# A change to a kernel

A Trainium2 kernel in raw Bass. Each change is traced through the code before it is run; then its result is given, and at the end why.

## The inputs

From the reference program:

~~~python
kernel_name = 'mk_xattn_seq_d4_seqx_r2_4c1af9'
~~~

The reference program's inputs, by name, type and shape:

~~~text
x: float32 [8, 512, 512]
ctx_2048: float32 [8, 512, 1024]
mask_S_fk1: float32 [512]
mask_S_fk0: float32 [512]
L0_xattn_Wq: float32 [512, 1024]
L0_xattn_Wk: float32 [1024, 1024]
L0_xattn_Wv: float32 [1024, 1024]
L0_xattn_Wo: float32 [1024, 512]
L0_xattn_bo: float32 [512]
L0_xattn_token_indices_A: int32 [2]
L0_xattn_token_indices_B: int32 [2]
L1_xattn_wq: float32 [512, 512]
L1_xattn_wk: float32 [1024, 128]
L1_xattn_wv: float32 [1024, 128]
L1_xattn_wo: float32 [512, 512]
L1_xattn_norm_w: float32 [512]
L2_xattn_wq: float32 [512, 512]
L2_xattn_wk: float32 [1024, 128]
L2_xattn_wv: float32 [1024, 128]
L2_xattn_wo: float32 [512, 512]
L2_xattn_norm_w: float32 [512]
L3_xattn_wq: float32 [512, 512]
L3_xattn_wk: float32 [1024, 128]
L3_xattn_wv: float32 [1024, 128]
L3_xattn_wo: float32 [512, 512]
L3_xattn_norm_w: float32 [512]
~~~

## The kernel

This version passes the check below. Parts that the changes do not touch are left out, as marked.

~~~python
from contextlib import ExitStack
import concourse.bass as bass
from concourse import mybir
P = 128
W = 512
F32 = mybir.dt.float32
F32R = mybir.dt.float32r
I32 = mybir.dt.int32
ALU = mybir.AluOpType
ACT = mybir.ActivationFunctionType
AX = mybir.AxisListType
B = 8
C = 512
CT = 1024
S = 512
INNER0 = 1024
INNER = 512
KV = 128
LAYERS = 3
PROJ = INNER0 + LAYERS * KV
KT = S // P
QT = S // P
CK = C // P
EPS = 1e-5
SUPPRESS = 20.0
DMA = 16
SHIFT = 96
BIAS = 64
def as_f32(ap):
    return ap.bitcast(F32)
def project_context(nc, name, ctx_t, weights, scratch, is_k):
    KC = CT // P
    VP = 3
    WB = PROJ // P if is_k else KT * VP
    NCH = KC // 2
    CHUNK_AT = {2 * j + 1: j for j in range(NCH)}
    with ExitStack() as mem:
        def sb(n, shape, dt):
            return mem.enter_context(nc.sbuf_tensor(f"{name}_{n}", shape, dt))
        def sem(n):
            return mem.enter_context(nc.semaphore(f"{name}_{n}"))
# ... lines 42 to 47 left out
        ps = mem.enter_context(nc.psum_tensor(f"{name}_ps", [P, 2, W], F32))
# ... lines 49 to 54 left out
        stored = [sem(f"stored{i}") for i in range(2)]
        w_rows = weights.rearrange("(k p) n -> p k n", p=P)
        taken = out_lo if is_k else out_hi
        def chunk_view(j):
            return raw[:, j % 2, 0:2 * S].rearrange("p (k s) -> p k s", k=2)
        def width(n):
            return W if is_k or n % VP < 2 else LAYERS * KV
        def raw_count(b, j):
            return b * (DMA * NCH // 2) + DMA * (KC // 2 + j // 2 + 1)
        block = mem.enter_context(nc.Block())
        @block.gpsimd
        def _(pool):
            for credit in (taken, *stored):
                pool.sem_inc(credit, 1)
        @block.sync
        def _(sp):
            def load(b, place, j):
                sp.wait_ge(lo_done, place * NCH + KC + j - 1)
                src = ctx_t[b].rearrange("(k p) s -> p k s", p=P)
                sp.dma_start(chunk_view(j), src[:, 2 * j:2 * j + 2, :]).then_inc(raw_in[j % 2], DMA)
            for k in range(KC):
                if k >= 2:
                    sp.wait_ge(lo_done, k - 1)
                sp.dma_start(raw[:, k % 2, :], w_rows[:, k, :]).then_inc(raw_in[k % 2], DMA)
            for j in range(NCH):
                load(0, 0, j)
            with sp.Fori(0, B // 2) as bb:
                for par in range(2):
                    b = bb * 2 + par
                    for n in range(WB):
                        m = par * WB + n
                        sp.wait_ge(taken, 1 + b * WB + n + 1)
                        if is_k:
                            dst = scratch[b, n].rearrange("c p s -> p c s")
                        else:
                            dst = scratch[b, n // VP][:, (n % VP) * W:(n % VP) * W + width(n)]\
                                .rearrange("p (c s) -> p c s", c=1)
                        src = out[m % 2][:, :, 0:width(n)]
                        sp.dma_start(dst, as_f32(src) if is_k else src).then_inc(stored[m % 2], DMA)
                        if n in CHUNK_AT:
                            load((b + 1) % B, b + 1, CHUNK_AT[n])
            for i in range(2):
                sp.wait_ge(stored[i], 1 + DMA * WB * B // 2)
        @block.scalar
        def _(act):
            def round_chunk(place, par, j):
                act.wait_ge(raw_in[j % 2], raw_count(place, j))
                act.activation(c_hi[par][:, 2 * j:2 * j + 2, :], chunk_view(j), ACT.Copy).then_inc(hi_done, 1)
            for k in range(KC):
                act.wait_ge(raw_in[k % 2], DMA * (k // 2 + 1))
                act.activation(w_hi[:, k, :], raw[:, k % 2, :], ACT.Copy).then_inc(hi_done, 1)
            for j in range(NCH):
                round_chunk(0, 0, j)
            with act.Fori(0, B // 2) as bb:
                for par in range(2):
                    b = bb * 2 + par
                    for n in range(WB):
                        m = par * WB + n
                        w = width(n)
                        act.wait_ge(block_done, b * WB + n + 1)
                        act.wait_ge(stored[m % 2], 1 + bb * (DMA * WB) + DMA * (m // 2))
                        act.activation(out[m % 2][:, 0, 0:w], ps[:, m % 2, 0:w], ACT.Copy).then_inc(out_hi, 1)
                        if n in CHUNK_AT:
                            round_chunk(b + 1, 1 - par, CHUNK_AT[n])
        @block.vector
        def _(dve):
            def rest_chunk(place, par, j):
                dve.wait_ge(hi_done, place * NCH + KC + j + 1)
                dve.tensor_tensor(c_lo[par][:, 2 * j:2 * j + 2, :], chunk_view(j),
                                  as_f32(c_hi[par][:, 2 * j:2 * j + 2, :]), ALU.subtract).then_inc(lo_done, 1)
            for k in range(KC):
                dve.wait_ge(hi_done, k + 1)
                dve.tensor_tensor(w_lo[:, k, :], raw[:, k % 2, :], as_f32(w_hi[:, k, :]), ALU.subtract)\
                    .then_inc(lo_done, 1)
            for j in range(NCH):
                rest_chunk(0, 0, j)
            with dve.Fori(0, B // 2) as bb:
                for par in range(2):
                    b = bb * 2 + par
                    for n in range(WB):
                        m = par * WB + n
                        if is_k:
                            dve.wait_ge(out_hi, b * WB + n + 1)
                            dve.tensor_tensor(out[m % 2][:, 1, :], ps[:, m % 2, :], as_f32(out[m % 2][:, 0, :]),
                                              ALU.subtract).then_inc(out_lo, 1)
                        if n in CHUNK_AT:
                            rest_chunk(b + 1, 1 - par, CHUNK_AT[n])
        @block.tensor
        def _(pe):
            with pe.Fori(0, B // 2) as bb:
                for par in range(2):
                    b = bb * 2 + par
                    pe.wait_ge(lo_done, (b + 1) * NCH + KC)
                    for n in range(WB):
                        m = par * WB + n
                        if par == 0 and n < 2:
                            pe.wait_ge(taken, 1 + b * WB)
                        else:
                            pe.wait_ge(taken, 1 + b * WB + n - 1)
                        for k in range(KC):
                            if is_k:
                                pairs = [(w, c[par][:, k, :]) for w, c in ((w_hi, c_hi), (w_hi, c_lo), (w_lo, c_hi))]
                                pairs = [(w[:, k, n * P:(n + 1) * P], c) for w, c in pairs]
                            else:
                                t, c0 = n // VP, (n % VP) * W
                                pairs = [(c[par][:, k, t * P:(t + 1) * P], w[:, k, c0:c0 + width(n)])
                                         for c, w in ((c_hi, w_hi), (c_hi, w_lo), (c_lo, w_hi))]
                            for i, (stationary, moving) in enumerate(pairs):
                                last = pe.matmul(ps[:, m % 2, 0:width(n)], stationary, moving,
                                                 start=(k == 0 and i == 0), stop=(k == KC - 1 and i == 2))
                        last.then_inc(block_done, 1)
class Kind:
    def __init__(self, layers, inner, head, shared_kv):
        self.layers = layers
        self.d = head
        self.T = inner // P
        self.H = P // head
        self.shared = shared_kv
        self.PASS = 4 * head // P
        self.NS = self.H // 2 * KT
        self.M = self.H * QT
        self.KHEADS = 1 if shared_kv else self.H
        assert self.M == 2 * self.NS and self.T % RING == 0
RING = 4
AHEAD = 3
def attention_layers(nc, name, kind, x_in, x_out, k_scratch, v_scratch, wq, wo, norm_w=None, bias=None):
    L, d, T, H, NS, M, PASS = kind.layers, kind.d, kind.T, kind.H, kind.NS, kind.M, kind.PASS
    N = L * B
    has_norm = norm_w is not None
    scale = d ** -0.5
    UT = T // RING
    PV = 2 * KT
    SPLIT_AT = T - AHEAD
    RS = 4 if kind.shared else 1
    RES = 4 if kind.shared else 2
    UR = CK // RES
    XT = CK if has_norm else CK // 2
    XC = CK // XT
    SQ = 2 * CK - 1
    with ExitStack() as mem:
        def sb(n, shape, dt):
            return mem.enter_context(nc.sbuf_tensor(f"{name}_{n}", shape, dt))
        def sem(n):
            return mem.enter_context(nc.semaphore(f"{name}_{n}"))
# ... lines 199 to 202 left out
        x_hi = sb("x_hi", [P, CK, S], F32R)
        x_lo = sb("x_lo", [P, CK, S], F32R)
        x_raw = sb("x_raw", [P, XT, S], F32)
# ... lines 206 to 213 left out
        probs = sb("probs", [P, NS, 2, S], F32)
        stage = sb("stage", [P, 2, S], F32)
# ... lines 216 to 218 left out
        ones = sb("ones", [P, P if has_norm else d], F32)
        if has_norm:
            w_raw = sb("w_raw", [P, 1, 4 * W], F32)
            qf = sb("qf", [P, S], F32)
            inv = sb("inv", [P, S], F32)
            sq = sb("sq", [P, 2, S], F32)
            ms = sb("ms", [P, 2, S], F32)
            nw = sb("nw", [P, CK], F32)
        else:
# ... lines 228 to 237 left out
        ps = mem.enter_context(nc.psum_tensor(f"{name}_ps", [P, 8, W], F32))
        MAXB, OUTB, DENB = (4, 5), 6, 7
        TURNB, QB, SUMB = 4, 5, 5
        OB = (4, 5, 2, 3)
# ... lines 242 to 251 left out
        x_in_s = sem("x_in")
        x_hi_done = sem("x_hi_done")
        x_split = sem("x_split")
        sq_step = sem("sq_step")
# ... lines 256 to 258 left out
        q_proj = sem("q_proj")
# ... lines 260 to 269 left out
        scored = sem("scored")
        exped = sem("exped")
        pv = sem("pv")
        recip_done = sem("recip_done")
        normed = sem("normed")
        o_hi = sem("o_hi")
        o_lo = sem("o_lo")
# ... lines 277 to 279 left out
        stored = [sem(f"stored{i}") for i in range(RES)]
        def bank(i):
            return ps[:, i, :]
        def k_head(h):
            return 0 if kind.shared else h
        def rows(p):
            return SHIFT if p == PASS - 1 else P
        def place(it, t):
            return (it + 1, t - T) if t >= T else (it, t)
        def ring_count(it, t):
            return it * UT + t // RING + 1
        WCH = 2 * T * P * CK // (4 * W)
        HALF = WCH // 2
        def chunk(w, c):
            src = w.rearrange("(k p) n -> p k n", p=P)
            n = src.shape[1] // HALF
            return src[:, (c % HALF) * n:(c % HALF + 1) * n, :]
        def raw_chunk(c, slot):
            n = (CK if c < HALF else T) // HALF
            return w_raw[:, slot, :].rearrange("p (k n) -> p k n", k=n), range((c % HALF) * n, (c % HALF + 1) * n)
# ... lines 300 to 302 left out
        def _(sp):
            def load_k(it, t, n=None):
                s = t % RING
                b, l = (0, 0) if n is None else (n % B, n // B)
                for i, part in enumerate((0, 1, 0)):
                    at = (i * d) % P
                    dst = as_f32(k_ops[at:at + d, s, :, (i * d) // P, :])
                    if kind.shared:
                        src = k_scratch[b, INNER0 // P + l, part][t * d:(t + 1) * d, :]
                        src = src.rearrange("(h p) s -> p h s", h=1)
                    else:
                        src = k_scratch[b, t, part].rearrange("(h p) s -> p h s", h=H)
                    sp.dma_start(dst, src).then_inc(k_in[s], DMA)
            def load_q(it, t):
                s = t % RING
                sp.wait_ge(q_lo, it * T + t + 1)
                for h in range(H):
                    for i, part in enumerate((qn_hi, qn_hi, qn_lo)):
                        at = (i * d) % P
                        sp.dma_start(as_f32(q_ops[at:at + d, s, h, (i * d) // P, :]),
                                     as_f32(part[h * d:(h + 1) * d, :])).then_inc(q_in[s], DMA)
            def load_v(t, n=None):
                b, l = (0, 0) if n is None else (n % B, n // B)
                src = v_scratch[b].rearrange("k p n -> p k n")
                if kind.shared:
                    sp.dma_start(v[:, :, :], src[:, :, bass.ds(INNER0 + l * KV, KV)]).then_inc(v_in, DMA)
                else:
                    sp.dma_start(v[:, :, :], src[:, :, t * P:(t + 1) * P]).then_inc(v_in, DMA)
            def load_x(b, c):
                src = x_in[b].rearrange("(k p) s -> p k s", p=P)[:, c * XT:(c + 1) * XT, :]
                sp.dma_start(x_raw[:, :, :], src).then_inc(x_in_s, DMA)
# ... lines 334 to 368 left out
            with sp.Fori(0, N) as it:
                nxt = (it + 1) % N
                for t in range(T):
# ... lines 372 to 389 left out
                    if t == SPLIT_AT:
                        for c in range(1, XC):
                            sp.wait_ge(x_split, (it + 1) * XC + c)
                            load_x(nxt % B, c)
                    if t == T - 1:
                        src = x_in[it % B]
                        sp.wait_ge(added, 1 + it * CK)
                        if not has_norm:
                            sp.wait_ge(x_split, (it + 2) * XC)
                        for o in range(RS):
                            sp.dma_start(x_res[:, o, :], src[o * P:(o + 1) * P, :]).then_inc(res_in[o], DMA)
                    if not kind.shared:
                        sp.wait_ge(pv, 1 + (it * T + t + 1) * PV)
                        load_v((t + 1) % T, it if t + 1 < T else nxt)
                    if t < T - 1:
                        load_q(it_q, t_q)
                if kind.shared:
                    sp.wait_ge(pv, 1 + (it + 1) * (T * PV))
                    load_v(0, nxt)
                for o in range(CK):
                    sp.wait_ge(added, 1 + it * CK + o + 1)
                    sp.dma_start(x_out[it % B][o * P:(o + 1) * P, :], results[:, o % RES, :])                        .then_inc(stored[o % RES], DMA)
                    if o + RS < CK:
                        sp.dma_start(x_res[:, (o + RS) % RS, :],
# ... lines 414 to 416 left out
            for i in range(RES):
                sp.wait_ge(stored[i], 1 + N * UR * DMA)
            sp.wait_ge(x_in_s, (N + 1) * XC * DMA)
            for t in range(AHEAD):
                sp.wait_ge(k_in[t], ring_count(N, t) * (3 * DMA))
# ... lines 422 to 424 left out
        def _(pool):
            for credit in (scored, pv, added, normed, *stored):
                pool.sem_inc(credit, 1)
            pool.memset(ident[:, :], 0.0).then_inc(consts, 1)
            pool.wait_ge(consts, 1)
            pool.affine_select(out=ident[:, :], in_=ident[:, :], compare_op=ALU.not_equal, fill=1.0, base=0,
                               pattern=[[-1, P]], channel_multiplier=1).then_inc(consts, 1)
            if not has_norm:
                pool.iota(key_no_i, pattern=[[1, S]], base=0, channel_multiplier=0).then_inc(consts, 1)
            def split_x(n):
                for c in range(XC):
                    pool.wait_ge(x_hi_done, n * XC + c + 1)
                    for k in range(XT):
                        last = pool.tensor_tensor(x_lo[:, c * XT + k, :], x_raw[:, k, :],
                                                  as_f32(x_hi[:, c * XT + k, :]), ALU.subtract)
                    last.then_inc(x_split, 1)
            def squares(n):
                pool.wait_ge(x_in_s, (n + 1) * DMA)
                first = n * SQ
                pool.tensor_tensor(sq[:, 0, :], x_raw[:, 0, :], x_raw[:, 0, :], ALU.mult).then_inc(sq_step, 1)
                for k in range(1, CK):
                    pool.tensor_tensor(sq[:, 1, :], x_raw[:, k, :], x_raw[:, k, :], ALU.mult).then_inc(sq_step, 1)
                    pool.wait_ge(sq_step, first + 2 * k)
                    pool.tensor_tensor(sq[:, 0, :], sq[:, 0, :], sq[:, 1, :], ALU.add).then_inc(sq_step, 1)
                    if k < CK - 1:
                        pool.wait_ge(sq_step, first + 2 * k + 1)
            def rest_q(it, t):
                if has_norm:
                    pool.wait_ge(q_hi, it * T + t + 1)
                    pool.tensor_tensor(qn_lo[:, :], qf[:, :], as_f32(qn_hi[:, :]), ALU.subtract).then_inc(q_lo, 1)
            def rest_output(it, t):
                pool.wait_ge(o_hi, it * T + t + 1)
                pool.tensor_tensor(a_lo[:, t, :], stage[:, t % 2, :], as_f32(a_hi[:, t, :]), ALU.subtract)\
                    .then_inc(o_lo, 1)
            if has_norm:
                squares(0)
            split_x(0)
            for t in range(AHEAD):
                rest_q(0, t)
            with pool.Fori(0, N) as it:
                for t in range(T):
                    if t > 0:
                        rest_output(it, t - 1)
                    if t == SPLIT_AT:
                        split_x(it + 1)
                    if t == T - 1:
                        rest_output(it, t)
                    rest_q(*place(it, t + AHEAD))
                    if has_norm and t == SPLIT_AT - 1:
                        squares(it + 1)
        @block.scalar
        def _(act):
            def round_chunk(c, slot, count, l=0):
                act.wait_ge(w_in[slot], count * DMA)
                raw, ks = raw_chunk(c, slot)
                if c < HALF and has_norm:
                    act.wait_ge(nw_in, (l + 1) * DMA)
                for i, k in enumerate(ks):
                    if c < HALF and has_norm:
                        ins = act.activation(wq_hi[:, k, :], raw[:, i, :], ACT.Copy, scale=nw[:, k:k + 1])
                    else:
                        ins = act.activation((wq_hi if c < HALF else wo_hi)[:, k, :], raw[:, i, :], ACT.Copy)
                ins.then_inc(w_rounded, 1)
            def round_x(n, c):
                act.wait_ge(x_in_s, (n * XC + c + 1) * DMA)
                act.activation(x_hi[:, c * XT:(c + 1) * XT, :], x_raw[:, :, :], ACT.Copy).then_inc(x_hi_done, 1)
            def inv_rms(n):
                act.wait_ge(ms_step, 2 * (n + 1))
                act.activation(inv[:, :], ms[:, 1, :], ACT.Sqrt, scale=scale * scale).then_inc(inv_done, 1)
            def round_q(it, t, first=False):
                if has_norm:
                    act.wait_ge(q_taken, it * T + t + 1)
                else:
                    act.wait_ge(q_proj, it * T + t + 1)
                if not first:
                    it_p, t_p = (it, t - 1) if t > 0 else (it - 1, T - 1)
                    act.wait_ge(q_in[t_p % RING], ring_count(it_p, t_p) * (3 * H * DMA))
                if has_norm:
                    act.activation(qn_hi[:, :], qf[:, :], ACT.Copy).then_inc(q_hi, 1)
                else:
                    act.activation(qn_hi[:, :], bank(QB), ACT.Copy, scale=scale).then_inc(q_hi, 1)
            def shift(it, t):
                act.wait_ge(turned, it * T + t + 1)
                for h in range(H):
                    ins = act.activation(q_ops[SHIFT:SHIFT + 1, t % RING, h, PASS - 1, :],
                                         ps[32 * h:32 * h + 1, TURNB, :], ACT.Copy)
                ins.then_inc(shifted, 1)
            def round_output(it, t):
                act.wait_ge(normed, 1 + it * T + t + 1)
                act.activation(a_hi[:, t, :], stage[:, t % 2, :], ACT.Copy).then_inc(o_hi, 1)
            if has_norm:
                round_x(0, 0)
                round_chunk(0, 0, 1)
                inv_rms(0)
            else:
                for c in range(WCH):
                    round_chunk(c, c % 2, c // 2 + 1)
                    if c < XC:
                        round_x(0, c)
            for t in range(AHEAD):
                round_q(0, t, first=(t == 0))
            shift(0, 0)
            with act.Fori(0, N) as it:
                for t in range(T):
                    for s in range(NS):
                        act.wait_ge(scored, 1 + (it * T + t) * NS + s + 1)
                        act.activation(probs[:, s], ps[:, 2 * (s % 2):2 * (s % 2) + 2, :], ACT.Exp)\
                            .then_inc(exped, 1)
                        if t == SPLIT_AT and s % 2 == 1 and s // 2 < XC:
                            round_x(it + 1, s // 2)
                        if t > 0 and s == NS // 2:
                            round_output(it, t - 1)
                        if has_norm and t == 0 and s == NS // 2:
                            with act.If(it % B == 0):
# ... lines 539 to 542 left out
                    shift(*place(it, t + 1))
                    if has_norm and t == SPLIT_AT:
                        inv_rms(it + 1)
                    round_q(*place(it, t + AHEAD))
                    if t == T - 1:
                        round_output(it, t)
        @block.vector
        def _(dve):
            dve.memset(max_cols[:, :], 0.0).then_inc(consts_v, 1)
            dve.memset(ones[:, :], 1.0).then_inc(consts_v, 1)
            dve.memset(as_f32(q_ops[X0:P, :, :, PASS - 1, :]), 0.0).then_inc(consts_v, 1)
            dve.memset(as_f32(k_ops[X0:P, :, :, PASS - 1, :]), 0.0).then_inc(consts_v, 1)
            dve.wait_ge(consts_v, 4)
            dve.memset(as_f32(k_ops[SHIFT:SHIFT + 1, :, :, PASS - 1, :]), 1.0).then_inc(consts_v, 1)
            if not has_norm:
                dve.wait_ge(rows_in, 5 * DMA)
                dve.wait_ge(consts, 3)
                step = [0]
                def then(ins):
                    step[0] += 1
                    ins.then_inc(brow_step, 1)
                    dve.wait_ge(brow_step, step[0])
# ... lines 565 to 580 left out
            def rest_chunk(c, slot, count):
                dve.wait_ge(w_rounded, count)
                raw, ks = raw_chunk(c, slot)
                hi, lo = (wq_hi, wq_lo) if c < HALF else (wo_hi, wo_lo)
                for i, k in enumerate(ks):
                    if c < HALF and has_norm:
                        ins = dve.scalar_tensor_tensor(out=lo[:, k, :], in0=raw[:, i, :], scalar=nw[:, k:k + 1],
                                                       in1=as_f32(hi[:, k, :]), op0=ALU.mult, op1=ALU.subtract)
                    else:
                        ins = dve.tensor_tensor(lo[:, k, :], raw[:, i, :], as_f32(hi[:, k, :]), ALU.subtract)
                ins.then_inc(w_split, 1)
            def mean_square(n):
                dve.wait_ge(ssum_done, n + 1)
                dve.tensor_scalar(ms[:, 0, :], bank(SUMB), 1.0 / C, EPS, ALU.mult, ALU.add).then_inc(ms_step, 1)
                dve.wait_ge(ms_step, 2 * n + 1)
                dve.reciprocal(ms[:, 1, :], ms[:, 0, :]).then_inc(ms_step, 1)
            def take_q(it, t, first=False):
                if has_norm:
                    dve.wait_ge(q_proj, it * T + t + 1)
                    if not first:
                        dve.wait_ge(q_lo, it * T + t)
                    dve.wait_ge(inv_done, it + 1)
                    dve.tensor_tensor(qf[:, :], bank(QB), inv[:, :], ALU.mult).then_inc(q_taken, 1)
                else:
                    dve.wait_ge(q_hi, it * T + t + 1)
                    dve.scalar_tensor_tensor(out=qn_lo[:, :], in0=bank(QB), scalar=scale, in1=as_f32(qn_hi[:, :]),
                                             op0=ALU.mult, op1=ALU.subtract).then_inc(q_lo, 1)
            def reduce_max(it, t, n):
                dve.wait_ge(smax, (it * T + t) * M + n + 1)
                col = n % QT + 32 * (n // QT)
                dve.tensor_reduce(max_cols[:, col:col + 1], bank(MAXB[n % 2]),
                                  AX.X, ALU.max, negate=True).then_inc(reduced, 1)
            if has_norm:
                rest_chunk(0, 0, 1)
                mean_square(0)
            else:
                for c in range(WCH):
                    rest_chunk(c, c % 2, c + 1)
            for t in range(AHEAD):
                take_q(0, t, first=(t == 0))
            for n in range(M):
                reduce_max(0, 0, n)
            with dve.Fori(0, N) as it:
                for t in range(T):
                    for n in range(M):
                        reduce_max(*place(it, t + 1), n)
                        if has_norm and t == SPLIT_AT and n == NS:
                            mean_square(it + 1)
                        if has_norm and t == 0 and n == M // 2:
                            with dve.If(it % B == 0):
                                rest_chunk(1, 0, 2 * (it // B) + 2)
                        if has_norm and t == SPLIT_AT and n == M // 2 + 2:
                            with dve.If(it % B == B - 1):
                                rest_chunk(0, 0, 2 * (it // B) + 3)
                    dve.wait_ge(pv, 1 + (it * T + t + 1) * PV)
                    if t < 2:
                        if not has_norm:
                            dve.wait_ge(stored[t], 1 + it * (2 * DMA))
                    else:
                        dve.wait_ge(o_lo, it * T + t - 1)
                    dve.reciprocal(stage[:, t % 2, :], bank(DENB)).then_inc(recip_done, 1)
                    take_q(*place(it, t + AHEAD))
                    dve.wait_ge(recip_done, it * T + t + 1)
                    dve.tensor_tensor(stage[:, t % 2, :], bank(OUTB), stage[:, t % 2, :], ALU.mult).then_inc(normed, 1)
                for o in range(CK):
                    dve.wait_ge(o_proj, it * CK + o + 1)
                    dve.wait_ge(res_in[o % RS], (it * (CK // RS) + o // RS + 1) * DMA)
                    dve.wait_ge(stored[o % RES], 1 + it * (UR * DMA) + o // RES * DMA)
                    if has_norm:
                        ins = dve.tensor_tensor(results[:, o % RES, :], bank(OB[o]), x_res[:, o % RS, :], ALU.add)
# ... lines 651 to 656 left out
        def _(pe):
            bank_q = q_taken if has_norm else q_lo
            def sum_squares(n):
                pe.wait_ge(sq_step, (n + 1) * SQ)
                pe.matmul(bank(SUMB), ones[:, :], sq[:, 0, :], start=True, stop=True).then_inc(ssum_done, 1)
            def project_q(it, t, first=False):
                if t == 0:
                    pe.wait_ge(x_split, (it + 1) * XC)
                if t == 0 and has_norm:
                    pe.wait_ge(ms_step, 2 * it + 1)
                    if not first:
                        pe.wait_ge(w_split, 2 * (it // B) + 1)
                for k in range(CK):
                    for i, (w, x) in enumerate(((wq_hi, x_hi), (wq_hi, x_lo), (wq_lo, x_hi))):
                        last = pe.matmul(bank(QB), w[:, k, t * P:(t + 1) * P], x[:, k, :],
                                         start=(k == 0 and i == 0), stop=(k == CK - 1 and i == 2))
                last.then_inc(q_proj, 1)
            def maxima(it, t, n):
                s = t % RING
                if n == 0:
                    pe.wait_ge(k_in[s], ring_count(it, t) * (3 * DMA))
                    pe.wait_ge(q_in[s], ring_count(it, t) * (3 * H * DMA))
                elif n >= 2:
                    pe.wait_ge(reduced, (it * T + t) * M + n - 1)
                h, q = n // QT, n % QT
                for p in range(PASS):
                    last = pe.matmul(bank(MAXB[n % 2]), q_ops[0:rows(p), s, h, p, q * P:(q + 1) * P],
                                     k_ops[0:rows(p), s, k_head(h), p, :], start=(p == 0), stop=(p == PASS - 1))
                last.then_inc(smax, 1)
            def turn(it, t):
                pe.wait_ge(reduced, (it * T + t + 1) * M)
                for q in range(QT):
                    last = pe.transpose(ps[:, TURNB, q * P:(q + 1) * P], max_cols[:, q:q + P], ident[:, :])
                last.then_inc(turned, 1)
            def scores(it, t, n):
                s, kt, hp = t % RING, n // (H // 2), n % (H // 2)
                if n == 0:
                    pe.wait_ge(shifted, it * T + t + 1)
                if n >= 2:
                    pe.wait_ge(exped, (it * T + t) * NS + n - 1)
                for j in range(2):
                    h = 2 * hp + j
                    for p in range(PASS):
                        last = pe.matmul(bank(2 * (n % 2) + j), k_ops[:, s, k_head(h), p, kt * P:(kt + 1) * P],
                                         q_ops[:, s, h, p, :], start=(p == 0), stop=(p == PASS - 1))
                last.then_inc(scored, 1)
            def outputs(it, t, kt, part):
                if kt == 0 and part == 0:
                    if kind.shared:
                        if t == 0:
                            pe.wait_ge(v_in, (it + 1) * DMA)
                    else:
                        pe.wait_ge(v_in, (it * T + t + 1) * DMA)
                    pe.wait_ge(normed, 1 + it * T + t)
                pe.wait_ge(exped, (it * T + t) * NS + (kt + 1) * (H // 2))
                for h in range(H):
                    rhs = probs[:, kt * (H // 2) + h // 2, h % 2, :]
                    c0 = (t if kind.shared else h) * d
                    lhs = v[:, kt, c0:c0 + d] if part == 0 else ones[:, 0:d]
                    last = pe.matmul(ps[h * d:(h + 1) * d, OUTB if part == 0 else DENB, :], lhs, rhs,
                                     start=(kt == 0), stop=(kt == KT - 1), skip_group_check=True)
                last.then_inc(pv, 1)
            def project_out(o, tiles):
                for t in tiles:
                    for i, (w, a) in enumerate(((wo_hi, a_hi), (wo_hi, a_lo), (wo_lo, a_hi))):
                        last = pe.matmul(bank(OB[o]), w[:, t, o * P:(o + 1) * P], a[:, t, :],
                                         start=(t == 0 and i == 0), stop=(t == T - 1 and i == 2))
                if T - 1 in tiles:
                    last.then_inc(o_proj, 1)
            pe.wait_ge(consts, 2)
            pe.wait_ge(consts_v, 5)
# ... lines 728 to 737 left out
            for n in range(M):
                if n == 1:
                    pe.wait_ge(bank_q, AHEAD)
                maxima(0, 0, n)
            turn(0, 0)
            with pe.Fori(0, N) as it:
                for t in range(T):
                    pieces = [(kt, part) for kt in range(KT) for part in range(2)]
                    for n in range(H // 2):
                        if t == 0 and n == 1:
                            pe.wait_ge(added, 1 + it * CK)
                        scores(it, t, n)
                    if t == 0 and H == 2:
                        pe.wait_ge(added, 1 + it * CK)
                    for r in range(NS):
                        maxima(*place(it, t + 1), 2 * r)
                        if r == 0:
                            pe.wait_ge(bank_q, it * T + t + AHEAD)
                        summing = has_norm and t == SPLIT_AT and r == NS // 2
                        if summing:
# ... lines 758 to 760 left out
                            maxima(*place(it, t + 1), 2 * r + 1)
                        if H // 2 + r < NS:
                            scores(it, t, H // 2 + r)
                        upto = min((r + 1) * (PV // NS) if H == 2 else r, PV - 1)
                        while PV - len(pieces) < upto:
                            outputs(it, t, *pieces.pop(0))
                        if summing:
                            pe.wait_ge(ms_step, 2 * it + 3)
                            maxima(*place(it, t + 1), 2 * r + 1)
                    turn(*place(it, t + 1))
                    for piece in pieces:
                        outputs(it, t, *piece)
                    project_q(*place(it, t + AHEAD))
                if has_norm:
                    pe.wait_ge(w_split, 2 * (it // B) + 2)
                pe.wait_ge(o_lo, (it + 1) * T - 1)
                pe.wait_ge(shifted, (it + 1) * T + 1)
                project_out(0, range(T - 1))
                pe.wait_ge(bank_q, (it + 1) * T + AHEAD)
                project_out(1, range(T - 1))
                pe.wait_ge(o_lo, (it + 1) * T)
                project_out(0, [T - 1])
                project_out(1, [T - 1])
                pe.wait_ge(exped, (it + 1) * (T * NS))
                for o in range(2, CK):
                    project_out(o, range(T))
def build(nc, a, out):
    k_scratch = nc.dram_tensor("k_scratch", (B, PROJ // P, 2, P, S), F32, kind="Internal").ap()
    v_scratch = nc.dram_tensor("v_scratch", (B, KT, P, PROJ), F32, kind="Internal").ap()
    project_context(nc, "kp", a["ctx_t"], a["wk"], k_scratch, True)
    project_context(nc, "vp", a["ctx_t"], a["wv"], v_scratch, False)
    bias = dict(bo=a["bo"], mask_a=a["mask_a"], mask_b=a["mask_b"], tok_a=a["tok_a"], tok_b=a["tok_b"])
    attention_layers(nc, "a0", Kind(1, INNER0, 64, False), a["x_t"], out, k_scratch, v_scratch,
                     a["wq0"], a["wo0"], bias=bias)
    attention_layers(nc, "a1", Kind(LAYERS, INNER, 32, True), out, out, k_scratch, v_scratch,
                     a["wq"], a["wo"], norm_w=a["norm_w"])
def kernel(**inputs):
# ... lines 798 to 819 left out
    aps = {n: nc.dram_tensor(f"in_{n}", x.shape, mybir.dt.from_np(x.dtype), kind="ExternalInput").ap()
           for n, x in arrays.items()}
    out = nc.dram_tensor("out_t", (B, C, S), F32, kind="ExternalOutput").ap()
# ... lines 823 to 826 left out
~~~

## The check

Each version is built for the chip and then run in the instruction-level simulator with its race detector on. The run must end, and the outputs must be finite and agree with the reference within bounds. A version can fail by a data race, a semaphore race, a deadlock, NaN or inf, wrong values, a read of memory that it has not written, or a refusal by the build. The simulator fills memory that was never written with NaN and refuses most reads of bytes that still belong to an earlier tile.

## Change 1, to the kernel above

~~~diff
--- before.py
+++ after.py
@@ -183,14 +183,19 @@
     has_norm = norm_w is not None
     scale = d ** -0.5
     UT = T // RING
-    PV = 2 * KT
+    PRE = KT - 1 if has_norm else KT
+    SUMS = (PRE - 1) * (H // 2)
+    LATE = 1 if has_norm else 0
+    XAT = (5,) if has_norm else (3, 6)
+    OUT_AT = (2, 3, 5, NS - 1) if has_norm else (1, 2, 3)
+    PARTS, EARLY = 4, (3 if has_norm else 2)
     SPLIT_AT = T - AHEAD
     RS = 4 if kind.shared else 1
     RES = 4 if kind.shared else 2
     UR = CK // RES
     XT = CK if has_norm else CK // 2
     XC = CK // XT
-    SQ = 2 * CK - 1
+    SQ = CK
     with ExitStack() as mem:
         def sb(n, shape, dt):
             return mem.enter_context(nc.sbuf_tensor(f"{name}_{n}", shape, dt))
@@ -221,7 +226,7 @@
             w_raw = sb("w_raw", [P, 1, 4 * W], F32)
             qf = sb("qf", [P, S], F32)
             inv = sb("inv", [P, S], F32)
-            sq = sb("sq", [P, 2, S], F32)
+            sq = sb("sq", [P, CK, S], F32)
             ms = sb("ms", [P, 2, S], F32)
             nw = sb("nw", [P, CK], F32)
         else:
@@ -270,6 +275,8 @@
         scored = sem("scored")
         exped = sem("exped")
         pv = sem("pv")
+        summed = sem("summed")
+        den_done = sem("den_done")
         recip_done = sem("recip_done")
         normed = sem("normed")
         o_hi = sem("o_hi")
@@ -399,12 +406,12 @@
                         for o in range(RS):
                             sp.dma_start(x_res[:, o, :], src[o * P:(o + 1) * P, :]).then_inc(res_in[o], DMA)
                     if not kind.shared:
-                        sp.wait_ge(pv, 1 + (it * T + t + 1) * PV)
+                        sp.wait_ge(pv, 1 + (it * T + t + 1) * KT)
                         load_v((t + 1) % T, it if t + 1 < T else nxt)
                     if t < T - 1:
                         load_q(it_q, t_q)
                 if kind.shared:
-                    sp.wait_ge(pv, 1 + (it + 1) * (T * PV))
+                    sp.wait_ge(pv, 1 + (it + 1) * (T * KT))
                     load_v(0, nxt)
                 for o in range(CK):
                     sp.wait_ge(added, 1 + it * CK + o + 1)
@@ -431,23 +438,20 @@
                                pattern=[[-1, P]], channel_multiplier=1).then_inc(consts, 1)
             if not has_norm:
                 pool.iota(key_no_i, pattern=[[1, S]], base=0, channel_multiplier=0).then_inc(consts, 1)
-            def split_x(n):
-                for c in range(XC):
-                    pool.wait_ge(x_hi_done, n * XC + c + 1)
-                    for k in range(XT):
-                        last = pool.tensor_tensor(x_lo[:, c * XT + k, :], x_raw[:, k, :],
-                                                  as_f32(x_hi[:, c * XT + k, :]), ALU.subtract)
-                    last.then_inc(x_split, 1)
-            def squares(n):
-                pool.wait_ge(x_in_s, (n + 1) * DMA)
-                first = n * SQ
-                pool.tensor_tensor(sq[:, 0, :], x_raw[:, 0, :], x_raw[:, 0, :], ALU.mult).then_inc(sq_step, 1)
+            def sum_squares(n):
                 for k in range(1, CK):
-                    pool.tensor_tensor(sq[:, 1, :], x_raw[:, k, :], x_raw[:, k, :], ALU.mult).then_inc(sq_step, 1)
-                    pool.wait_ge(sq_step, first + 2 * k)
-                    pool.tensor_tensor(sq[:, 0, :], sq[:, 0, :], sq[:, 1, :], ALU.add).then_inc(sq_step, 1)
-                    if k < CK - 1:
-                        pool.wait_ge(sq_step, first + 2 * k + 1)
+                    pool.wait_ge(sq_step, n * SQ + k)
+                    pool.tensor_tensor(sq[:, 0, :], sq[:, 0, :], sq[:, k, :], ALU.add).then_inc(sq_step, 1)
+            def sum_probs(it, t):
+                for i in range(1, PRE):
+                    for hp in range(H // 2):
+                        n = i * (H // 2) + hp
+                        if n == H // 2:
+                            pool.wait_ge(pv, 1 + (it * T + t) * KT + 1)
+                        if i > 1:
+                            pool.wait_ge(summed, (it * T + t) * SUMS + n - H + 1)
+                        pool.wait_ge(exped, (it * T + t) * NS + n + 1)
+                        pool.tensor_tensor(probs[:, hp], probs[:, hp], probs[:, n], ALU.add).then_inc(summed, 1)
             def rest_q(it, t):
                 if has_norm:
                     pool.wait_ge(q_hi, it * T + t + 1)
@@ -457,21 +461,19 @@
                 pool.tensor_tensor(a_lo[:, t, :], stage[:, t % 2, :], as_f32(a_hi[:, t, :]), ALU.subtract)\
                     .then_inc(o_lo, 1)
             if has_norm:
-                squares(0)
-            split_x(0)
+                sum_squares(0)
             for t in range(AHEAD):
                 rest_q(0, t)
             with pool.Fori(0, N) as it:
                 for t in range(T):
+                    sum_probs(it, t)
                     if t > 0:
                         rest_output(it, t - 1)
-                    if t == SPLIT_AT:
-                        split_x(it + 1)
+                    if has_norm and t == SPLIT_AT - 1:
+                        sum_squares(it + 1)
                     if t == T - 1:
                         rest_output(it, t)
                     rest_q(*place(it, t + AHEAD))
-                    if has_norm and t == SPLIT_AT - 1:
-                        squares(it + 1)
         @block.scalar
         def _(act):
             def round_chunk(c, slot, count, l=0):
@@ -488,6 +490,9 @@
             def round_x(n, c):
                 act.wait_ge(x_in_s, (n * XC + c + 1) * DMA)
                 act.activation(x_hi[:, c * XT:(c + 1) * XT, :], x_raw[:, :, :], ACT.Copy).then_inc(x_hi_done, 1)
+            def squares(n):
+                act.wait_ge(x_in_s, (n + 1) * DMA)
+                act.activation(sq[:, :, :], x_raw[:, :, :], ACT.Square).then_inc(sq_step, 1)
             def inv_rms(n):
                 act.wait_ge(ms_step, 2 * (n + 1))
                 act.activation(inv[:, :], ms[:, 1, :], ACT.Sqrt, scale=scale * scale).then_inc(inv_done, 1)
@@ -514,6 +519,7 @@
                 act.activation(a_hi[:, t, :], stage[:, t % 2, :], ACT.Copy).then_inc(o_hi, 1)
             if has_norm:
                 round_x(0, 0)
+                squares(0)
                 round_chunk(0, 0, 1)
                 inv_rms(0)
             else:
@@ -521,7 +527,7 @@
                     round_chunk(c, c % 2, c // 2 + 1)
                     if c < XC:
                         round_x(0, c)
-            for t in range(AHEAD):
+            for t in range(AHEAD - LATE):
                 round_q(0, t, first=(t == 0))
             shift(0, 0)
             with act.Fori(0, N) as it:
@@ -532,6 +538,8 @@
                             .then_inc(exped, 1)
                         if t == SPLIT_AT and s % 2 == 1 and s // 2 < XC:
                             round_x(it + 1, s // 2)
+                        if has_norm and s == 1:
+                            round_q(*place(it, t - 1 + AHEAD))
                         if t > 0 and s == NS // 2:
                             round_output(it, t - 1)
                         if has_norm and t == 0 and s == NS // 2:
@@ -543,9 +551,14 @@
                     shift(*place(it, t + 1))
                     if has_norm and t == SPLIT_AT:
                         inv_rms(it + 1)
-                    round_q(*place(it, t + AHEAD))
+                    if not has_norm:
+                        round_q(*place(it, t + AHEAD))
+                    if has_norm and t == SPLIT_AT - 1:
+                        squares(it + 1)
                     if t == T - 1:
                         round_output(it, t)
+            if has_norm:
+                round_q(N, AHEAD - 1)
         @block.vector
         def _(dve):
             dve.memset(max_cols[:, :], 0.0).then_inc(consts_v, 1)
@@ -610,12 +623,32 @@
                 col = n % QT + 32 * (n // QT)
                 dve.tensor_reduce(max_cols[:, col:col + 1], bank(MAXB[n % 2]),
                                   AX.X, ALU.max, negate=True).then_inc(reduced, 1)
+            def split_x(n, c):
+                dve.wait_ge(x_hi_done, n * XC + c + 1)
+                dve.tensor_tensor(x_lo[:, c * XT:(c + 1) * XT, :], x_raw[:, :, :],
+                                  as_f32(x_hi[:, c * XT:(c + 1) * XT, :]), ALU.subtract).then_inc(x_split, 1)
+            def reciprocals(it, t, parts):
+                n = S // PARTS
+                for i in parts:
+                    if i == 0:
+                        dve.wait_ge(den_done, it * T + t + 1)
+                        if not has_norm and t < 2:
+                            dve.wait_ge(stored[t], 1 + it * (2 * DMA))
+                        if t >= 2:
+                            dve.wait_ge(o_lo, it * T + t - 1)
+                    dve.reciprocal(stage[:, t % 2, i * n:(i + 1) * n], bank(DENB)[:, i * n:(i + 1) * n])                        .then_inc(recip_done, 1)
+            def normalise(it, t):
+                dve.wait_ge(recip_done, (it * T + t + 1) * PARTS)
+                dve.tensor_tensor(stage[:, t % 2, :], bank(OUTB), stage[:, t % 2, :], ALU.mult).then_inc(normed, 1)
             if has_norm:
+                split_x(0, 0)
                 rest_chunk(0, 0, 1)
                 mean_square(0)
             else:
                 for c in range(WCH):
                     rest_chunk(c, c % 2, c + 1)
+                    if c < XC:
+                        split_x(0, c)
             for t in range(AHEAD):
                 take_q(0, t, first=(t == 0))
             for n in range(M):
@@ -626,22 +659,28 @@
                         reduce_max(*place(it, t + 1), n)
                         if has_norm and t == SPLIT_AT and n == NS:
                             mean_square(it + 1)
+                        if t > 0 and n == 0:
+                            if not has_norm:
+                                reciprocals(it, t - 1, range(PARTS - 1, PARTS))
+                            else:
+                                normalise(it, t - 1)
+                        if t > 0 and n == 1 and not has_norm:
+                            normalise(it, t - 1)
+                        if t == SPLIT_AT and n in XAT:
+                            split_x(it + 1, XAT.index(n))
                         if has_norm and t == 0 and n == M // 2:
                             with dve.If(it % B == 0):
                                 rest_chunk(1, 0, 2 * (it // B) + 2)
                         if has_norm and t == SPLIT_AT and n == M // 2 + 2:
                             with dve.If(it % B == B - 1):
                                 rest_chunk(0, 0, 2 * (it // B) + 3)
-                    dve.wait_ge(pv, 1 + (it * T + t + 1) * PV)
-                    if t < 2:
-                        if not has_norm:
-                            dve.wait_ge(stored[t], 1 + it * (2 * DMA))
+                    reciprocals(it, t, range(EARLY))
+                    take_q(*place(it, t + AHEAD))
+                    if t < T - 1:
+                        reciprocals(it, t, range(EARLY, PARTS - 1 + LATE))
                     else:
-                        dve.wait_ge(o_lo, it * T + t - 1)
-                    dve.reciprocal(stage[:, t % 2, :], bank(DENB)).then_inc(recip_done, 1)
-                    take_q(*place(it, t + AHEAD))
-                    dve.wait_ge(recip_done, it * T + t + 1)
-                    dve.tensor_tensor(stage[:, t % 2, :], bank(OUTB), stage[:, t % 2, :], ALU.mult).then_inc(normed, 1)
+                        reciprocals(it, t, range(EARLY, PARTS))
+                        normalise(it, t)
                 for o in range(CK):
                     dve.wait_ge(o_proj, it * CK + o + 1)
                     dve.wait_ge(res_in[o % RS], (it * (CK // RS) + o // RS + 1) * DMA)
@@ -659,18 +698,19 @@
             def sum_squares(n):
                 pe.wait_ge(sq_step, (n + 1) * SQ)
                 pe.matmul(bank(SUMB), ones[:, :], sq[:, 0, :], start=True, stop=True).then_inc(ssum_done, 1)
-            def project_q(it, t, first=False):
-                if t == 0:
+            def project_q(it, t, tiles=range(CK), first=False):
+                if t == 0 and 0 in tiles:
                     pe.wait_ge(x_split, (it + 1) * XC)
-                if t == 0 and has_norm:
+                if t == 0 and 0 in tiles and has_norm:
                     pe.wait_ge(ms_step, 2 * it + 1)
                     if not first:
                         pe.wait_ge(w_split, 2 * (it // B) + 1)
-                for k in range(CK):
+                for k in tiles:
                     for i, (w, x) in enumerate(((wq_hi, x_hi), (wq_hi, x_lo), (wq_lo, x_hi))):
                         last = pe.matmul(bank(QB), w[:, k, t * P:(t + 1) * P], x[:, k, :],
                                          start=(k == 0 and i == 0), stop=(k == CK - 1 and i == 2))
-                last.then_inc(q_proj, 1)
+                if CK - 1 in tiles:
+                    last.then_inc(q_proj, 1)
             def maxima(it, t, n):
                 s = t % RING
                 if n == 0:
@@ -700,8 +740,8 @@
                         last = pe.matmul(bank(2 * (n % 2) + j), k_ops[:, s, k_head(h), p, kt * P:(kt + 1) * P],
                                          q_ops[:, s, h, p, :], start=(p == 0), stop=(p == PASS - 1))
                 last.then_inc(scored, 1)
-            def outputs(it, t, kt, part):
-                if kt == 0 and part == 0:
+            def outputs(it, t, kt):
+                if kt == 0:
                     if kind.shared:
                         if t == 0:
                             pe.wait_ge(v_in, (it + 1) * DMA)
@@ -710,12 +750,20 @@
                     pe.wait_ge(normed, 1 + it * T + t)
                 pe.wait_ge(exped, (it * T + t) * NS + (kt + 1) * (H // 2))
                 for h in range(H):
-                    rhs = probs[:, kt * (H // 2) + h // 2, h % 2, :]
                     c0 = (t if kind.shared else h) * d
-                    lhs = v[:, kt, c0:c0 + d] if part == 0 else ones[:, 0:d]
-                    last = pe.matmul(ps[h * d:(h + 1) * d, OUTB if part == 0 else DENB, :], lhs, rhs,
+                    last = pe.matmul(ps[h * d:(h + 1) * d, OUTB, :], v[:, kt, c0:c0 + d],
+                                     probs[:, kt * (H // 2) + h // 2, h % 2, :],
                                      start=(kt == 0), stop=(kt == KT - 1), skip_group_check=True)
                 last.then_inc(pv, 1)
+            def denominators(it, t):
+                pe.wait_ge(summed, (it * T + t + 1) * SUMS)
+                for kt in (0, *range(PRE, KT)):
+                    for h in range(H):
+                        last = pe.matmul(ps[h * d:(h + 1) * d, DENB, :], ones[:, 0:d],
+                                         probs[:, kt * (H // 2) + h // 2, h % 2, :],
+                                         start=(kt == 0), stop=(kt == 0 if PRE == KT else kt == KT - 1),
+                                         skip_group_check=True)
+                last.then_inc(den_done, 1)
             def project_out(o, tiles):
                 for t in tiles:
                     for i, (w, a) in enumerate(((wo_hi, a_hi), (wo_hi, a_lo), (wo_lo, a_hi))):
@@ -742,7 +790,6 @@
             turn(0, 0)
             with pe.Fori(0, N) as it:
                 for t in range(T):
-                    pieces = [(kt, part) for kt in range(KT) for part in range(2)]
                     for n in range(H // 2):
                         if t == 0 and n == 1:
                             pe.wait_ge(added, 1 + it * CK)
@@ -750,6 +797,8 @@
                     if t == 0 and H == 2:
                         pe.wait_ge(added, 1 + it * CK)
                     for r in range(NS):
+                        if has_norm and r == NS - 1:
+                            outputs(it, t, KT - 1)
                         maxima(*place(it, t + 1), 2 * r)
                         if r == 0:
                             pe.wait_ge(bank_q, it * T + t + AHEAD)
@@ -761,16 +810,22 @@
                             maxima(*place(it, t + 1), 2 * r + 1)
                         if H // 2 + r < NS:
                             scores(it, t, H // 2 + r)
-                        upto = min((r + 1) * (PV // NS) if H == 2 else r, PV - 1)
-                        while PV - len(pieces) < upto:
-                            outputs(it, t, *pieces.pop(0))
+                        if r in OUT_AT and not (r == NS - 1 and has_norm):
+                            outputs(it, t, OUT_AT.index(r))
                         if summing:
                             pe.wait_ge(ms_step, 2 * it + 3)
                             maxima(*place(it, t + 1), 2 * r + 1)
+                    if not has_norm:
+                        outputs(it, t, KT - 1)
+                    else:
+                        denominators(it, t)
                     turn(*place(it, t + 1))
-                    for piece in pieces:
-                        outputs(it, t, *piece)
-                    project_q(*place(it, t + AHEAD))
+                    if has_norm:
+                        project_q(*place(it, t + AHEAD))
+                    else:
+                        project_q(*place(it, t + AHEAD), tiles=range(CK // 2))
+                        denominators(it, t)
+                        project_q(*place(it, t + AHEAD), tiles=range(CK // 2, CK))
                 if has_norm:
                     pe.wait_ge(w_split, 2 * (it // B) + 2)
                 pe.wait_ge(o_lo, (it + 1) * T - 1)
~~~

### Trace

1. The diff, in order. (a) `PV` goes; `PRE`, `SUMS`, `LATE`, `XAT`, `OUT_AT`, `PARTS`, `EARLY` arrive; `SQ` becomes 4. (b) `sq` grows to four rows. (c) Semaphores `summed`, `den_done`. (d) SP `pv` targets use `KT`. (e) Pool loses `split_x` and the squaring; gains `sum_squares`, `sum_probs`, which adds into `probs[:, hp]`. (f) ACT gains `squares`; in the norm layer `round_q` moves to `s == 1` of the next turn, with one call after the loop. (g) DVE gains `split_x`, sliced `reciprocals`, and `normalise`, mostly deferred. (h) PE splits `project_q`, reshapes `outputs` (bank 6), adds `denominators` (bank 7).

2. Constants. a0: T=8, H=2, NS=4, M=8, KT=4, PRE=4, SUMS=3, SPLIT_AT=5, XC=2. a1: T=4, H=4, NS=8, M=16, PRE=3, SUMS=4, SPLIT_AT=1, XC=1. `pv` now rises 4 a turn, matching `(it * T + t + 1) * KT`. Both SP uses wait for all V reads.

3. Pool sums, a1, turn 0. n=2 waits `pv` ≥ 2 (`1 + 0 + 1`) and `exped` ≥ 3; n=3 `exped` ≥ 4; n=4 `summed` ≥ 1; n=5 `summed` ≥ 2. So each add waits for the earlier add on the same hp. a0: n=1 waits `pv`, n=2 `summed` ≥ 1, n=3 ≥ 2. Does the in-place write hit a PE read? Only `outputs` kt=0 reads those slots, and `pv` covers it. Later pieces read other slots.

4. Can the next turn's Exp overwrite slots that Pool or `denominators` still read? `denominators` waits `summed` ≥ (turn+1)*SUMS; the next `scores` follow it on PE, where the Trainium skill says matmuls complete in program order; ACT waits `scored`. Closed for both layers, the a0 placement between two `project_q` halves included.

5. Coverage of the denominator. a1 uses kt (0, 3): slots 0,1 hold kt 0..2, slots 6,7 hold kt 3. Slot 3's Exp is finished because `outputs(KT-1)` waited for all eight. a0 uses kt 0 alone, with start and stop both true. Heads sit in separate 32-row quadrants (d=32 or 64), so one head's start does not clear another's bits, as the Trainium skill's PSUM page states.

6. Bank 7. Might `denominators(t)` write while the reciprocal slices of t-1 read? `outputs` kt=0 waits `normed` ≥ 1+it*T+t, and `normalise(t-1)` waits `recip_done` ≥ 4*(turns). PE passes that before `denominators`. The forward direction is `den_done`, waited in slice 0; later slices follow on DVE. Bank 6: `den_done` comes after all `outputs`, hence `normalise` reads a finished OUTB. a0 slices: 0,1, then 2, then 3 at n=0 of the next turn, `normalise` at n=1. On the last turn 2,3 and `normalise` run at once. a1: 0..2, then 3, `normalise` at n=0. Four increments each.

7. Does deferral stall a0? PE at r=0 issues maxima 0 and 1; DVE reduces 0, does slice 3, reduces 1, normalises. At r=1, maxima 2 and 3 need `reduced` 1 and 2; then `outputs` kt=0 needs `normed`. No cycle. In a1 the first `outputs` is at r=2, after maxima 0. ACT's `round_output(t-1)` waits at s=2 or 4; neither score needed there follows the blocked output.

8. Stage reuse. For t ≥ 2 slice 0 waits `o_lo` ≥ it*T+t-1, Pool's read of t-2. For a0 t<2 the `stored[t]` wait is kept. For a1 t<2, DVE has already passed the `o_proj` waits of the previous `it`, which depend on PE's full `o_lo` wait. Closed.

9. Late Q in a1. Before the loop ACT rounds tiles 0 and 1; turn 0 rounds tile 2; turn 3 of `it` rounds `place(it, 5)` = (it+1, 1); the last call is (N, 2). No tile skipped. Pool's third prelude `rest_q` waits until ACT turn 0, s=1. That needs scores 0 and 1 with tile 0 only. PE's `bank_q` ≥ 3 needs `take_q(0,2)`, which needs `q_lo` ≥ 2, already available. A middle turn t: Pool finishes `sum_probs(t)`, then waits for tile t+3, rounded in ACT turn t+1; PE can reach it because `denominators(t)` is satisfied. At the end of an `it`, `rest_output(T-1)` precedes the late `rest_q`, so `project_out` is not held.

10. SP in the late scheme. `load_q(t+3)` in SP turn t holds SP until ACT turn t+1, s=1. `squares(it+1)` runs on ACT at the end of turn 0, before that point, and waits `x_in_s`. Could SP be stuck ahead of the x load? The load of part 0 is in the left-out lines. The printed `range(1, XC)` at `SPLIT_AT` shows part 0 is issued elsewhere, and the left-out block in the turn stands before `load_q`; a placement in turn 0 works. If it stood in turn 1 there would be a cycle. Not decidable from the printed lines. The end of `it` has `x_res` before and DVE's `stored` wait on the previous `it`, so a held SP does not block `added` in a1.

11. Squares. `sq_step`: ACT adds 1, Pool adds 3, total 4 = `SQ`. Pool waits n*4+k for k=1..3, and PE 4(n+1). Can ACT's increment for n+1 mix with Pool's for n? ACT passed `inv_rms(n)`, hence `ms_step`, `ssum_done` and PE's wait first. This also protects `sq` from being overwritten.

12. `x_raw` reuse. In the loop `squares` precedes `round_x` on ACT (strict FIFO), so `x_split` covers it. In the prelude `round_x(0,0)` comes first, so `x_split` = 1 alone does not. Printed `load_q` waits `q_lo`, which follows `inv_done` and thus `squares(0)`; tile 0's load has to precede the prelude maxima. That orders the next x load if SP issues it in the loop.

13. `split_x` on DVE. a1: n=5 of turn 1 waits ACT s=1. a0: n=3 waits s=1, n=6 waits s=3, whose score is issued at r=2; SP's part 1 waits the split at n=3. No cycle. `x_hi` and `x_lo` are free because turn SPLIT_AT's scores follow the last `project_q` of this `it` (tile T-1). Prelude a0: chunk 0, split 0, chunk 1, split 1 mirrors ACT.

14. Legality. Pool's new operands are SBUF; ACT Square and DVE subtract use SBUF fp32 or F32R as before. a0's `project_q` halves keep one group in bank 5 while `denominators` uses bank 7. `sq` grows by 4 KiB per partition; the full total cannot be formed with allocations left out. The prelude calls of `project_q` are left out too; a keyword `first` suits the new signature.

15. Forecast: the riskiest access is Pool's in-place add into `probs[:, hp]`, closed by the `pv` wait before and the `summed` wait in `denominators`. No printed line yields a fault. The remaining risk is a hang through SP's unseen x load. A pass is expected.

Verdict before the run: it passes the check (chance of passing: 77 in 100).

### Result

The version passed the check.

## Why change 1 passed

A near version failed with a data race:

~~~text
RaceCondition: Single-core race (core 0)
READ(a0_probs) without proper synchronization with prior op WRITE(a0_probs) which is Pool instruction #9, but this READ is only synchronized with Pool instructions through #8.
Prior Instruction I-3124 :  PL TensorTensor wait:S[a0_exped]>=R[Pool_tmp_3120] out=[dt.float32@a0_probs_set:[[4096, 128], [1, 1024]]] in=[dt.float32@a0_probs_set:[[4096, 128], [1, 1024]], dt.float32@a0_probs_set+1024:[[4096, 128], [1, 1024]]] op=AluOpType.add  update:S[a0_summed]++1
[cut]
~~~

From that version to this one:

~~~diff
--- before.py
+++ after.py
@@ -450,5 +450,5 @@
                             pool.wait_ge(pv, 1 + (it * T + t) * KT + 1)
                         if i > 1:
-                            pool.wait_ge(summed, (it * T + t) * SUMS + n - H)
+                            pool.wait_ge(summed, (it * T + t) * SUMS + n - H + 1)
                         pool.wait_ge(exped, (it * T + t) * NS + n + 1)
                         pool.tensor_tensor(probs[:, hp], probs[:, hp], probs[:, n], ALU.add).then_inc(summed, 1)
~~~

The riskiest new code is Pool's running sum in place, `probs[:, hp]` plus `probs[:, n]`. Each add reads what the previous add on that `hp` wrote. The line that orders them is `pool.wait_ge(summed, (it * T + t) * SUMS + n - H + 1)`.

In a0 (`H` = 2, `SUMS` = 3), the adds in turn 0 are n = 1, 2, 3. The waits are `summed` ≥ 1 for n = 2 and ≥ 2 for n = 3, exactly the count left by the add before. In a1 (`H` = 4), n = 4 waits for 1 and n = 5 for 2, which are the adds of n = 2 and n = 3.

The near version drops the `+ 1`: n = 2 in a0 waits for 0 further increments. Its message names a Pool write with inputs at offset 0 and `+1024`, that is `probs[:, 0]` and `probs[:, 1]`, so the n = 1 add. The reader's instruction is cut. Of the turn's later reads of that slot, n = 3 waits for 1 and `denominators` for all of `SUMS`, so only the n = 2 add is left.

The deciding rule, from the message, is that a read needs synchronization covering the earlier Pool write, here a wait. The Trainium skill requires that wait for partitions written by a different core; these adds all start at the same partition, and of one core's own partitions it says that the core starts the next instruction as soon as it finishes its share of the one before. The near version on a chip: not run.

The trace in hindsight. The forecast was right. Step 3 decided it: the `summed` counts 1 and 2 order each add after its predecessor on the same `hp`, and step 4 guards the last reader.

Step 3 is false in "Only `outputs` kt=0 reads those slots": `denominators` also reads them, through kt 0, after its `summed` wait. Step 5 is false in "Slot 3's Exp": kt 3 in a1 is slots 6 and 7.

Steps 10, 12 and 14 leaned on left-out lines (the x load, the prelude calls, the allocations). The pass settles, for the simulator, that no hang or refusal followed there.

To carry over. When an accumulation in place is moved to Pool, count the increments before each add and check that its wait target includes the add whose result it reads, for every head count used.
